# A change to a kernel

A Trainium2 kernel in raw Bass. Each change is traced through the code before it is run; then its result is given, and at the end why.

## The inputs

From the reference program:

~~~python
kernel_name = 'mk_conv_attn_hybrid_d2_conv_nhwc768_r4_7e7bc7'
~~~

The reference program's inputs, by name, type and shape:

~~~text
x: float32 [8, 32, 32, 192]
L0_conv_qkv_w: float32 [192, 576]
L0_conv_qkv_b: float32 [576]
L0_conv_proj_w: float32 [192, 192]
L0_conv_proj_b: float32 [192]
L0_conv_rel_pos_h: float32 [63, 16]
L0_conv_rel_pos_w: float32 [63, 16]
L1_attn_Wq: float32 [192, 192]
L1_attn_bq: float32 [192]
L1_attn_Wk: float32 [192, 192]
L1_attn_bk: float32 [192]
L1_attn_Wv: float32 [192, 192]
L1_attn_bv: float32 [192]
L1_ffn_W1: float32 [16, 192, 192]
L1_ffn_b1: float32 [16, 192]
L1_ffn_W2: float32 [16, 192, 192]
L1_ffn_b2: float32 [16, 192]
L1_ffn_Wg: float32 [16, 192]
L1_ffn_bg: float32 [16]
~~~

## The kernel

This version passes the check below. Parts that the changes do not touch are left out, as marked.

~~~python
from contextlib import ExitStack
import concourse.bass as bass
import numpy as np
from concourse import mybir
F32 = mybir.dt.float32
F16 = mybir.dt.float16
I32 = mybir.dt.int32
ALU = mybir.AluOpType
ACT = mybir.ActivationFunctionType
AX = mybir.AxisListType
P = 128
B, HI, WI, C = 8, 32, 32, 192
L = HI * WI
T = B * L
NH, HD = 12, 16
GH = 4
NG = NH // GH
STEPS = B * NG
CC = C // 2
KT = L // P
QH = L // 512
VW = 2 * HD
REL = HI + WI
PAIR = 2 * L
ROUNDS = T // PAIR
NCH = 3
GROUPS = 32
MAXSCALE = 64.0
E_N = 16
def make_identity(nc, pool, ident, done):
    nc.gpsimd.memset(ident[:, :], 0.0).then_inc(done, 1)
# ... lines 32 to 38 stand in the diff
    KR = RH + (8 if rel else 0)
    NA = 2 if rel else 1
    MR = 64
    BLK = QH * KT
    UNITS = GH * KT
    HALVES = 2 * UNITS
    PER_BLK = HALVES // BLK
    MAXBLK = BLK - 3
    EARLY = PER_BLK * (BLK - MAXBLK)
    ITERS = STEPS // 2
    with ExitStack() as ctx:
        def sb(n, shape, dt):
            return ctx.enter_context(nc.sbuf_tensor(f"{name}_{n}", shape, dt))
        def sem(n):
            return ctx.enter_context(nc.semaphore(f"{name}_{n}"))
        if rel:
            A = [[sb(f"qrows{i}_{c}", [KR, GH, L], F16) for c in range(NA)] for i in range(2)]
            K = [sb(f"krows{i}", [KR, GH, L], F16) for i in range(2)]
            AM = [[sb(f"qmax{i}_{h}", [P, 2, L], F16) for h in range(2)] for i in range(2)]
            KM = [sb(f"kmax{i}", [P, 2, L], F16) for i in range(2)]
        else:
            A = [[sb(f"qrows{i}", [KR, GH, L], F16)] for i in range(2)]
            K = [sb(f"krows{i}", [KR, GH, L], F16) for i in range(2)]
            AM = [[sb(f"qmax{i}", [P, 2, L], F16)] * 2 for i in range(2)]
            KM = [sb(f"kmax{i}", [P, 2, L], F16) for i in range(2)]
        V = [sb(f"v{i}", [P, KT, GH, VW], F32) for i in range(2)]
        PT = sb("probs", [P, 2, GH, 512], F32)
        MX = [sb(f"halfmax{i}", [P, UNITS, 2], F32) for i in range(2)]
        MC = sb("rowmax", [P, UNITS], F32)
        MT = sb("rowmaxT", [UNITS, P], F16)
        OT = sb("outT", [P, QH, 512], F32)
        RC = sb("recip", [P, 4 * GH, 1], F32)
        OS = sb("out", [P, QH, 4 * GH, HD], F32)
        ident = sb("ident", [P, P], F32)
        psS = ctx.enter_context(nc.psum_tensor(f"{name}_psS", [P, 4, 512], F32))
        psR = ctx.enter_context(nc.psum_tensor(f"{name}_psR", [P, 3, 512], F32))
# ... lines 75 to 77 left out
        loaded = [sem(f"loaded{i}") for i in range(2)]
        loadedm = [sem(f"loadedm{i}") for i in range(2)]
        relrow = [sem(f"relrow{c}") for c in range(2)]
        mrow = sem("mrow")
        scores = sem("scores")
        exped = sem("exped")
        pvdone = sem("pvdone")
        ring_full = sem("ring_full")
        ring_free = sem("ring_free")
# ... lines 87 to 96 stand in the diff
        SCORES, PVS, HALFS = 2 * BLK, BLK, QH
        def jobs_of(u, first, last):
            after = [[] for _ in range(BLK + 1)]
            for blk in range(BLK):
                offset, j = (1, EARLY + PER_BLK * blk) if blk < MAXBLK else (2, PER_BLK * (blk - MAXBLK))
                if not (last and u + offset >= 2):
                    after[blk] += [("max", j + i, offset) for i in range(PER_BLK)]
            if not (last and u == 1):
                after[MAXBLK].insert(2, ("rows",))
            after[KT + 2].append(("back", 0, 0))
            if not (first and u == 0):
                after[2].append(("back", -1, 1))
            if last and u == 1:
                after[BLK].append(("back", 0, 1))
            return after
        FIRST = [("max", j, 0) for j in range(HALVES)] + [("rows",)] + [("max", j, 1) for j in range(EARLY)]
        PROLOGUE = len(FIRST)
        def number(first, last):
            at, out = 0, []
            for u in range(2):
                after = []
                for js in jobs_of(u, first, last):
                    after.append([(at + n, j) for n, j in enumerate(js)])
                    at += len(js)
                out.append(after)
            return out, at
        JOBS_FIRST, N_FIRST = number(True, False)
        JOBS, N_BODY = number(False, False)
        JOBS_LAST, _ = number(False, True)
# ... lines 126 to 137 left out
        def back_number(jobs, u, which, qh):
            return next(n for js in jobs[u] for n, j in js if j[0] == "back" and j[1] == which and j[2] == qh)
        def rows_number(jobs, u):
            return next(n for n, j in jobs[u][MAXBLK] if j[0] == "rows")
        def max_of(j):
            r, half, p, qt = j % 2, j // 2 % 2, j // 4 % 2, j // 8
            return r, half, p, qt, r * 16 + p * 8 + qt
        block = ctx.enter_context(nc.Block())
        def qk(s, part, kind):
# ... lines 147 to 204 stand in the diff
                    sp.dma_start(A[buf][c][R:R + 1, :, :].rearrange("o h (t q) -> o (h t) q", q=P), MT[:, :])\
                      .then_inc(mrow, 16)
# ... lines 207 to 216 stand in the diff
                             OS[:, qh, :, :].rearrange("p (t h) d -> p t (h d)", t=4)).then_inc(stored[qh], 16)
            for qh in range(QH):
                nc.sync.sem_inc(stored[qh], 16)
# ... lines 220 to 226 stand in the diff
                        at = 64 * r + HD
                        sp.dma_start(KM[i][at:at + WI, :, :], every(onehot_dram[HI:REL, :], 2)).then_inc(const_dma, 16)
                        for half in range(2):
                            cols = slice(512 * half, 512 * half + 512)
                            sp.dma_start(KM[i][at + WI:64 * r + 64, :, cols],
                                         every(onehot_dram[16 * half:16 * half + 16, cols], 2)).then_inc(const_dma, 16)
                    kh = bass.AP(onehot_dram.tensor, onehot_dram.offset, [[L, 4], [4 * L + P, KT], [1, P]])
                    for half in range(2):
                        w, h = QR + WI * half, RH + 4 * half
                        sp.dma_start(K[i][w:w + WI, :, :], every(onehot_dram[HI:REL, :], GH)).then_inc(const_dma, 16)
                        for head in range(GH):
# ... lines 238 to 254 stand in the diff
                        store(s, 0, base, back_number(jobs, u, 0, 0))
                if more:
                    row_of_maxima(1 - u, base + rows_number(jobs, u) + 4)
                else:
                    store(s, 1, base, back_number(jobs, u, 0, 1))
            for u in range(2):
                step(0, u, JOBS_FIRST, BASE0, True, False)
            with sp.Fori(1, ITERS - 1) as i:
                for u in range(2):
                    step(i, u, JOBS, base_of(i), False, False)
            for u in range(2):
                step(ITERS - 1, u, JOBS_LAST, base_of(ITERS - 1), False, True)
            for qh in range(QH):
                sp.wait_ge(stored[qh], 16 * STEPS + 16)
        @block.tensor
        def _(pe):
            def job(jn, j, base, slot, free, buf, halves, rows):
                pe.wait_ge(ring_free, base + free)
                if j[0] == "max":
                    r, half, p, qt, _ = max_of(j[1])
                    b = (buf + j[2]) % 2
                    at = slice(64 * r, 64 * r + MR)
                    mm = nc.tensor.matmul(psR[:, slot, :], AM[b][half][at, p, P * qt:P * qt + P],
                                          KM[b][at, p, 512 * half:512 * half + 512], start=True, stop=True)
                elif j[0] == "rows":
# ... lines 280 to 287 left out
            def scores_pair(buf, kt, qh, pair, n, pairs):
                pe.wait_ge(exped, pairs + n + 1)
                for j in range(2):
                    keys, queries = slice(P * kt, P * kt + P), slice(512 * qh, 512 * qh + 512)
                    h = 2 * pair + j
                    mm = nc.tensor.matmul(psS[:, (2 * n + j) % 4, :], K[buf][:, h, keys], A[buf][kt % NA][:, h, queries],
                                          start=True, stop=True)
                mm.then_inc(scores, 1)
            def pv(buf, blk, blks, halves):
                kt, qh = blk % KT, blk // KT
                pe.wait_ge(exped, 2 * (blks + blk + 1) + 2)
                if kt == 0:
                    pe.wait_ge(otc, halves + qh + 1)
                for h in range(GH):
                    mm = nc.tensor.matmul(psO[32 * h:32 * h + 32, :], V[buf][:, kt, h, :], PT[:, blk % 2, h, :],
                                          start=(kt == 0), stop=(kt == KT - 1))
                mm.then_inc(pvdone, 1)
            def step(i, u, jobs, base, first, last, slot, free):
                s = 2 * i + u
                blks, halves = s * BLK, s * QH
                pe.wait_ge(mrow, s * (16 * NROW) + 16 * NROW)
                pe.wait_ge(loaded[u], i * (16 * NLOAD) + 16 * NLOAD)
                for blk in range(BLK):
                    kt, qh = blk % KT, blk // KT
# ... lines 312 to 318 stand in the diff
                            job(jn, j, base, slot(jn), free(jn), u, halves, s + 1)
                    def last_pv():
                        if blk >= 1:
                            pv(u, blk - 1, blks, halves)
# ... lines 323 to 330 stand in the diff
                    pv(u, BLK - 1, blks, halves)
                    for jn, j in jobs[u][BLK]:
                        job(jn, j, base, slot(jn), free(jn), u, halves, s + 1)
            pe.wait_ge(const_done, 2)
            pe.wait_ge(const_dma, CONSTS)
            pe.wait_ge(loadedm[0], 16 * NLOADM)
            for n, j in enumerate(FIRST):
                if n == HALVES + 1:
                    pe.wait_ge(loadedm[1], 16 * NLOADM)
                job(n, j, 0, first_slot(n), n + 1, 0, 0, 0)
            for u in range(2):
                step(0, u, JOBS_FIRST, BASE0, True, False, lambda n: first_slot(BASE0 + n), lambda n: n + 1)
            with pe.Fori(1, ITERS - 1) as i:
                for u in range(2):
                    step(i, u, JOBS, base_of(i), False, False, slot_of, slot_free)
            for u in range(2):
                step(ITERS - 1, u, JOBS_LAST, base_of(ITERS - 1), False, True, slot_of, slot_free)
        @block.scalar
        def _(act):
            nc.scalar.sem_inc(exped, 2)
            nc.scalar.sem_inc(otc, 1)
            def copy_out(s, qh, before):
                act.wait_ge(pvdone, s * PVS + KT * (qh + 1) + 2)
                if before is not None:
                    act.wait_ge(ring_free, before + 4)
                nc.scalar.copy(OT[:, qh, :], psO[:, :]).then_inc(otc, 1)
            def step(i, u, first, last, before):
                s = 2 * i + u
                for n in range(2 * BLK):
                    blk, pair = n // 2, n % 2
                    act.wait_ge(scores, s * SCORES + n + 1)
                    act.wait_ge(pvdone, s * PVS + blk + 1)
                    b0 = 2 * n % 4
                    nc.scalar.activation(PT[:, blk % 2, 2 * pair:2 * pair + 2, :], psS[:, b0:b0 + 2, :], ACT.Exp,
                                         scale=scale).then_inc(exped, 1)
                    if n == 1 and not (first and u == 0):
                        copy_out(s - 1, 1, before(u - 1, 1))
                    if n == 2 * KT + 1:
                        copy_out(s, 0, before(u, 0))
                if last and u == 1:
                    copy_out(s, 1, before(u, 1))
            def before_first(u, qh):
                if u == 0:
                    return None
                return BASE0 + back_number(JOBS_FIRST, 0, 0, 0) if qh == 0 else BASE0 + back_number(JOBS_FIRST, 1, -1, 1)
            def before_in(base, prior, prior_jobs, jobs):
                def f(u, qh):
                    if qh == 0:
# ... lines 379 to 383 left out
            for u in range(2):
                step(0, u, True, False, before_first)
            step_1 = before_in(base_of(1), BASE0, JOBS_FIRST, JOBS)
            for u in range(2):
                step(1, u, False, False, step_1)
            with act.Fori(2, ITERS - 1) as i:
                for u in range(2):
                    step(i, u, False, False, before_in(base_of(i), base_of(i - 1), JOBS, JOBS))
            for u in range(2):
                step(ITERS - 1, u, False, True,
                     before_in(base_of(ITERS - 1), base_of(ITERS - 2), JOBS, JOBS_LAST))
        @block.vector
        def _(dve):
            nc.vector.sem_inc(pvdone, 2)
            nc.vector.sem_inc(ring_free, 3)
            def job(jn, j, base, slot, buf, steps):
                dve.wait_ge(ring_full, base + jn + 1)
                if j[0] == "max":
                    r, half, p, qt, unit = max_of(j[1])
                    mx = MX[(buf + j[2]) % 2]
                    nc.vector.tensor_reduce(mx[:, unit, half:half + 1], psR[:, slot, :], AX.X, ALU.max)\
                        .then_inc(ring_free, 1)
                    if j[1] == HALVES - 1:
                        dve.wait_ge(ring_free, base + jn + 4)
                        nc.vector.tensor_tensor(MC[:, :], mx[:, :, 0], mx[:, :, 1], ALU.max).then_inc(maxed, 1)
                elif j[0] == "rows":
                    if steps is not None:
                        dve.wait_ge(mrow, steps * (16 * NROW) + 16 * NROW)
                    nc.vector.tensor_scalar(MT[:, :], psR[0:UNITS, slot, 0:P], -1.0 / MAXSCALE, None, ALU.mult)\
                        .then_inc(ring_free, 1)
                else:
                    qh, half = j[2], steps * QH + j[1] * QH + j[2]
                    o = psR[:, slot, :].rearrange("p (x v) -> p x v", v=VW)
                    dve.wait_ge(ring_free, base + jn + 3)
                    nc.vector.reciprocal(RC[:, :, :], o[:, :, HD:HD + 1]).then_inc(recips, 1)
                    dve.wait_ge(recips, half + 1)
                    dve.wait_ge(stored[qh], steps * 16 + (16 * j[1] + 16))
                    nc.vector.tensor_tensor(OS[:, qh, :, :], o[:, :, 0:HD], RC[:, :, :].to_broadcast([P, 4 * GH, HD]),
                                            ALU.mult).then_inc(ring_free, 1)
            for n, j in enumerate(FIRST):
                job(n, j, 0, first_slot(n), 0, None)
            def step(i, u, jobs, base, slot):
                for js in jobs[u]:
                    for jn, j in js:
                        job(jn, j, base, slot(jn), u, 2 * i + u)
            for u in range(2):
                step(0, u, JOBS_FIRST, BASE0, lambda n: first_slot(BASE0 + n))
            with dve.Fori(1, ITERS - 1) as i:
                for u in range(2):
# ... lines 433 to 439 stand in the diff
    EPS = 1e-5
    with ExitStack() as ctx:
        def sb(n, shape, dt=F32):
            return ctx.enter_context(nc.sbuf_tensor(f"{name}_{n}", shape, dt))
        def ps(n, shape):
            return ctx.enter_context(nc.psum_tensor(f"{name}_{n}", shape, F32))
        def sem(n):
            return ctx.enter_context(nc.semaphore(f"{name}_{n}"))
        XN = sb("xnT", [CC, 2, PAIR])
        QF = sb("qk", [P, NCH, PAIR])
        HL = [sb(f"half{i}", [P, NCH, PAIR], F16) for i in range(2)]
# ... lines 451 to 474 left out
        if first:
# ... lines 476 to 483 left out
            HALF = sb("half", [CC, 4])
            RS = sb("rstd", [CC, 4])
            RT = sb("relT", [P, 2, 2 * HI - 1, GH])
            RTS = [sb(f"relThalf{i}", [P, 2, 2 * HI - 1, GH], F16) for i in range(2)]
            split = sem("split")
            RH = [[sb(f"rel{g}_{i}", [P, 2, PAIR], F16) for i in range(2)] for g in range(NG)]
# ... lines 490 to 495 left out
            rst = sem("rst")
            NR = NG * 2 * (HI // RX)
# ... lines 498 to 507 left out
            HALF = sb("half", [P, NT])
# ... lines 509 to 523 left out
        NW = 16 * (6 + (1 + 2 * GH * 2 if first else 2))
        def rel_views(g, half, hw, x0, bank):
            src = psR[:, bank, :].rearrange("p (b x y) -> p b x y", b=2, x=RX)
            dst = RH[g][half][:, hw, :].rearrange("p (b h w) -> p b h w", b=2, h=HI)
            if hw == 0:
                return [dst[:, b, x0:x0 + RX, :] for b in range(2)], [src[:, b] for b in range(2)]
            return ([dst[:, b, :, x0:x0 + RX] for b in range(2)],
                    [src[:, b].rearrange("p x y -> p y x") for b in range(2)])
        block = ctx.enter_context(nc.Block())
        @block.sync
        def _(sp):
            for dst, src in ((WQK, W["wqk"].rearrange("(c p) n -> p c n", p=CC)),
                             (WV, W["wv"].rearrange("(c p) n -> p c n", p=CC)),
                             (SC, CONST["sc"])):
                sp.dma_start(dst[:], src).then_inc(wload, 16)
            with nc.allow_non_contiguous_dma(reason="biases, once"):
                sp.dma_start(BQK[:, :], W["bqk"].rearrange("(m p) -> p m", p=P)).then_inc(wload, 16)
            for t in range(2):
                sp.dma_start(BV2[:, C * t:C * t + C], W["bv"].rearrange("(o n) -> o n", o=1).to_broadcast([P, C]))\
                  .then_inc(wload, 16)
            if first:
                sp.dma_start(G[:, :], CONST["group"]).then_inc(wload, 16)
                sp.wait_ge(preset, 3)
                for r in range(2):
                    for h in range(GH):
                        for hw in range(2):
                            row = 64 * r + HD * h
                            with nc.allow_non_contiguous_dma(reason="a small table, once"):
                                sp.dma_start(RT[row:row + HD, hw, :, h], W["relT"][hw]).then_inc(wload, 16)
            else:
                sp.dma_start(WP[:], W["proj_w"].rearrange("(c p) n -> p c n", p=CC)).then_inc(wload, 16)
                sp.dma_start(BP[:, :], W["proj_b"].rearrange("(o n) -> o n", o=1).to_broadcast([P, C]))\
# ... lines 556 to 558 left out
            nc.sync.sem_inc(rst if first else x2st, 16)
            def store_half(j, m, half):
                sp.wait_ge((hi, lo)[half], j * NCH + m + 1 + half)
                nc.sync.sem_inc(gate, 1)
                for r in range(2):
                    kind, g = (2 * m + r) // NG, (2 * m + r) % NG
                    dst = QK.rearrange("(b g) i k c t -> b g i k c t", g=NG)[bass.ds(2 * j, 2), g, half, kind]
                    sp.dma_start(dst.rearrange("b c t -> c b t"), HL[half][64 * r:64 * r + 64, m, :]
                                 .rearrange("p (b t) -> p b t", b=2)).then_inc(qkst, 16)
            with sp.Fori(0, ROUNDS) as j:
                if not first:
                    for q in range(4):
                        sp.wait_ge(x2, j * NT + 4 * (q + 1) + 4)
                        nc.sync.sem_inc(gate, 1)
                        dst = X2[bass.ds(j * PAIR + q * 512, 512), :].rearrange("(t p) c -> p t c", p=P)
                        sp.dma_start(dst, X[:, 4 * q:4 * q + 4, :]).then_inc(x2st, 16)
                for m, half in ((0, 0), (0, 1), (1, 0), (1, 1), (2, 0)):
                    store_half(j, m, half)
                sp.wait_ge(vt, j * (NT // 2) + NT // 2 + 2)
                nc.sync.sem_inc(gate, 1)
                for b in range(2):
                    for g in range(NG):
                        sp.dma_start(VN[j * (2 * NG) + (b * NG + g)],
                                     VT[:, b * KT:b * KT + KT, GH * g:GH * g + GH, :]).then_inc(vst, 16)
                if first:
                    for g in range(NG):
                        sp.wait_ge(rlo, j * NR + (NR // NG) * (g + 1) + 4)
# ... lines 586 to 593 stand in the diff
                    store_half(j, NCH - 1, 1)
# ... lines 595 to 601 stand in the diff
        def _(pool):
            nc.gpsimd.memset(HALF[:, :], -0.5).then_inc(preset, 1)
            if first:
                nc.gpsimd.memset(RT[:, :, :, :], 0.0).then_inc(preset, 1)
            else:
                make_identity(nc, pool, ident, made)
            pool.wait_ge(wload, NW)
            pool.wait_ge(preset, 3 if first else 2)
            with pool.Fori(0, ROUNDS) as j:
                if first:
                    pool.wait_ge(xnorm, j * PIECES + 1)
                    nc.gpsimd.sem_inc(gate, 1)
                    src = IN[:, bass.ds(j * PAIR, PAIR)].rearrange("(c p) t -> p c t", p=CC)
                    pool.dma_start(X[:, :, :], src).then_inc(xload, 16)
                    pool.wait_ge(dchain, j * DC + DC)
                    nc.gpsimd.tensor_tensor(RS[:, :], VE[:, :], HALF[:, :], ALU.pow).then_inc(rsq, 1)
                else:
# ... lines 619 to 621 left out
                    for b in range(2):
                        for g in range(NG):
                            pool.dma_start(O[:, KT * b:KT * b + KT, GH * HD * g:GH * HD * g + GH * HD],
                                           ON[j * (2 * NG) + (b * NG + g)].rearrange("(t p) c -> p t c", p=P))\
                                .then_inc(oload, 16)
                    pool.dma_start(X[:, :, :], IN[bass.ds(j * PAIR, PAIR), :].rearrange("(t p) c -> p t c", p=P))\
# ... lines 628 to 636 left out
        def _(pe):
# ... lines 638 to 642 left out
            def group_mean(n, j, src):
                pe.wait_ge(dchain, j * DC + (2, 6)[n])
                nc.tensor.matmul(psR[0:CC, n, 0:4], G[:, :], src, start=True, stop=True).then_inc(gps, 1)
# ... lines 646 to 668 left out
            def round_of(j, last):
                ahead = first and not last
# ... lines 671 to 706 left out
                if first:
                    n = 0
                    for g in range(NG):
# ... lines 710 to 713 left out
                        for hw in range(2):
                            for x0 in range(0, HI, RX):
                                pe.wait_ge(rlo, j * NR + (n + 1))
                                o = psR[:, n % 4, :].rearrange("p (b x y) -> p b x y", b=2, x=RX)
                                for x in range(RX):
                                    xx = x0 + x
                                    for i, (part, of) in enumerate(((0, 0), (0, 1), (1, 0))):
                                        table = RTS[part][r:r + 64, hw, HI - 1 - xx:2 * HI - 1 - xx, :]
                                        mm = nc.tensor.matmul(o[:, :, x, :], table.rearrange("p k h -> p (k h)"),
                                                              q[of][:, :, xx, :] if hw == 0 else q[of][:, :, :, xx],
# ... lines 724 to 729 left out
            with pe.Fori(0, ROUNDS - 1) as j:
                round_of(j, False)
            round_of(ROUNDS - 1, True)
        @block.scalar
        def _(act):
# ... lines 735 to 741 left out
            with act.Fori(0, ROUNDS) as j:
# ... lines 743 to 761 left out
                for m in range(NCH + 1):
                    for q in range(PAIR // 512 if m < NCH else 0):
                        act.wait_ge(qps, j * (4 * NCH) + (n + 1))
                        nc.scalar.activation(QF[:, m, 512 * q:512 * q + 512], psQ[:, n % 2, :], ACT.Identity,
                                             bias=BQK[:, m:m + 1], scale=1.0).then_inc(qf, 1)
                        n += 1
                    if m == 1:
                        act.wait_ge(qkst, j * 192 + 16)
                    if m > 0:
                        act.wait_ge(qf, j * (4 * NCH) + (4 * m + 2))
# ... lines 772 to 778 stand in the diff
                            for x0 in range(0, HI, RX):
                                act.wait_ge(rps, j * NR + (n + 1))
                                dst, src = rel_views(g, 0, hw, x0, n % 4)
                                for b in range(2):
                                    a = nc.scalar.copy(dst[b], src[b])
                                a.then_inc(rhi, 1)
                                n += 1
        @block.vector
        def _(dve):
# ... lines 788 to 804 left out
            def channel_moments(j):
                dve.wait_ge(xload, j * 16 + 16)
                for k in range(4):
                    c, b = k % 2, k // 2
                    for h in range(2):
                        t = b * L + 512 * h
# ... lines 811 to 825 left out
            def group_norm(j):
                dve.wait_ge(rsq, j + 1)
                dve.wait_ge(vt, j * (NT // 2) + 2)
                for k in range(4):
                    c, b = k % 2, k // 2
                    nc.vector.tensor_scalar(XN[:, c, b * L:b * L + L], X[:, c, b * L:b * L + L], GM[:, k:k + 1],
                                            RS[:, k:k + 1], ALU.subtract, ALU.mult).then_inc(xnorm, 1)
            def residual_and_norm(j):
                dve.wait_ge(xb, j + 1)
                for q in range(NT // 4 + 1):
                    tiles = range(4 * q, 4 * q + 4)
                    at = j * (3 * NT // 4) + 3 * q
                    if q < NT // 4:
# ... lines 839 to 845 left out
                        dve.wait_ge(st, at + 1)
# ... lines 847 to 850 left out
                        dve.wait_ge(st, at + 2)
# ... lines 852 to 858 left out
            def low_half(j, m, tokens=slice(0, PAIR)):
                dve.wait_ge(hi, j * NCH + m + 1)
                dve.wait_ge(qkst, j * 192 + 16)
                half = nc.vector.scalar_tensor_tensor(HL[1][:, m, tokens], QF[:, m, tokens], SC[:, m:m + 1],
# ... lines 863 to 867 left out
            def round_of(j, last):
                ahead = first and not last
# ... lines 870 to 877 left out
                for n in range(NT // 2):
# ... lines 879 to 883 left out
                    nc.vector.tensor_tensor(
                        VT[:, 2 * n:2 * n + 2, :, 0:HD].rearrange("p t h d -> p (t h) d"),
                        psV[:, n % 2, 0:2 * C].rearrange("p (x d) -> p x d", d=HD),
                        BV2[:, :].rearrange("p (x d) -> p x d", d=HD), ALU.add).then_inc(vt, 1)
                if not first:
                    low_half(j, 1)
                else:
                    n = 0
                    for g in range(NG):
                        for hw in range(2):
                            for x0 in range(0, HI, RX):
                                if n % 4 == 3 and n // 4 < PAIR // 512:
                                    at = 512 * (n // 4)
                                    low_half(j, NCH - 1, slice(at, at + 512))
                                dve.wait_ge(rhi, j * NR + (n + 1))
                                dst, src = rel_views(g, 1, hw, x0, n % 4)
                                high, _ = rel_views(g, 0, hw, x0, n % 4)
                                for b in range(2):
                                    a = nc.vector.tensor_tensor(dst[b], src[b], high[b], ALU.subtract)
# ... lines 903 to 913 left out
            with dve.Fori(0, ROUNDS - 1) as j:
                round_of(j, False)
            round_of(ROUNDS - 1, True)
# ... lines 917 to 921 left out
def route(nc, name, X2, ON, WG, BG, X3, SLOTS, TILES):
    NT = PAIR // P
    EPS = 1e-5
    with ExitStack() as ctx:
# ... lines 926 to 929 left out
        def sem(n):
            return ctx.enter_context(nc.semaphore(f"{name}_{n}"))
# ... lines 932 to 938 left out
        HALF = sb("half", [P, NT, 1])
# ... lines 940 to 954 left out
        TRI = sb("before", [P, P])
# ... lines 956 to 977 left out
        load = [sem(f"load{i}") for i in range(2)]
# ... lines 979 to 1006 left out
        def _(sp):
# ... lines 1008 to 1022 left out
            for u in range(2):
                sp.wait_ge(x3st[u], ROUNDS // 2 * 16 + 16)
# ... lines 1025 to 1065 left out
        def _(pe):
            pe.wait_ge(made, NMADE)
            pe.wait_ge(wload, 32)
            def logits_and_ranks(i, u, last):
                b, XM = i * 2 + u, XMs[u]
                pe.wait_ge(nm, b * NM + 5 + NM0)
                for t in range(NT):
                    if t % 2 == 0:
                        pe.wait_ge(xts, b * (NT // 2) + (t // 2 + 1))
                    for c in range(2):
                        at = 2 * P * (t % 2) + P * c
# ... lines 1077 to 1093 left out
            pe.wait_ge(ch, ROUNDS * CH)
# ... lines 1095 to 1100 left out
        def _(act):
            nc.scalar.sem_inc(xts, 4)
            def load_round(i, u):
# ... lines 1104 to 1108 left out
                for h in range(2):
                    for g in range(NG):
                        act.dma_start(Os[u][:, KT * h:KT * h + KT, GH * HD * g:GH * HD * g + GH * HD],
                                      ON[b * (2 * NG) + (h * NG + g)].rearrange("(t p) c -> p t c", p=P))\
                           .then_inc(load[u], 16)
                act.dma_start(Xs[u][:, :, 0:C], X2[bass.ds(b * PAIR, PAIR), :].rearrange("(t p) c -> p t c", p=P))\
                   .then_inc(load[u], 16)
# ... lines 1116 to 1129 left out
        def _(dve):
# ... lines 1131 to 1134 left out
            def normalise(i, u):
# ... lines 1136 to 1142 left out
                dve.wait_ge(load[u], i * 112 + 112)
# ... lines 1144 to 1199 left out
            def step(at, ins):
                ins.then_inc(fin, 1)
                dve.wait_ge(fin, at)
            dve.wait_ge(fin, 1)
            step(2, nc.vector.tensor_scalar(NTi[:, :], psC[0:E_N, 0:1], float(P - 1), None, ALU.add))
            step(3, nc.vector.tensor_scalar(NTi[:, :], NTi[:, :], 7, None, ALU.arith_shift_right))
            step(4, nc.vector.tensor_copy(NTe[:, :], NTi[:, :]))
            step(5, nc.vector.tensor_copy(NTB[:, :], NTe[:, :].to_broadcast([E_N, P])))
            dve.wait_ge(fin, 6)
            step(7, nc.vector.tensor_copy(END[:, :], psK[:, 0:E_N]))
            step(8, nc.vector.tensor_scalar(GE[:, :], END[:, :], JP[:, :], None, ALU.is_le))
            step(9, nc.vector.tensor_tensor(GEE[:, :], GE[:, :], END[:, :], ALU.mult))
            step(10, nc.vector.tensor_reduce(TL[:, 0:1], GE[:, :], AX.X, ALU.add))
            step(11, nc.vector.tensor_reduce(START[:, :], GEE[:, :], AX.X, ALU.max))
            step(12, nc.vector.tensor_tensor(START[:, :], JP[:, :], START[:, :], ALU.subtract))
            step(13, nc.vector.tensor_scalar(START[:, :], START[:, :], float(P), None, ALU.mult))
            step(14, nc.vector.tensor_scalar(BASE[:, :], TL[:, 0:1], float(CAP), None, ALU.mult))
            step(15, nc.vector.tensor_tensor(TL[:, 1:2], START[:, :], BASE[:, :], ALU.add))
            step(16, nc.vector.tensor_scalar(TL[:, 0:1], TL[:, 0:1], float(E_N - 1), None, ALU.min))
            dve.wait_ge(fin, 17)
            step(18, nc.vector.tensor_copy(TR[:, :], psC[0:2, 0:P]))
def experts(nc, name, X3, SLOTS, TILES, W1, B1, W2, B2, OUT):
# ... lines 1222 to 1225 left out
    with ExitStack() as ctx:
# ... lines 1227 to 1230 left out
        def sem(n):
            return ctx.enter_context(nc.semaphore(f"{name}_{n}"))
# ... lines 1233 to 1267 left out
        def load_slots(eng, j0, j1, done):
            with eng.Fori(j0, j1) as j:
                first = eng.value_load(TLs[0:1, 1, bass.ds(j, 1)], min_val=0, max_val=LIST - P)
                with nc.allow_non_contiguous_dma(reason="a slot to each partition"):
                    eng.dma_start(IXA[:, bass.ds(j, 1)], SLOTS[bass.ds(first, P), :]).then_inc(done, 16)
# ... lines 1273 to 1320 left out
        def _(pe):
# ... lines 1322 to 1324 left out
            def turn(dst, src, done):
                for c in range(2):
                    mm = nc.tensor.transpose(dst[0:CC, P * c:P * c + P], src[:, CC * c:CC * c + CC], ident[:, :])
                mm.then_inc(done, 1)
            def layer(dst, xT, w, e, done):
                for c in range(2):
                    k = CC + c
                    mm = nc.tensor.matmul(dst[:, 0:C], xT[0:k, c, :], w[0:k, c, bass.ds(e, 1), :]
                                          .rearrange("p o n -> p (o n)"), start=(c == 0), stop=(c == 1))
                mm.then_inc(done, 1)
# ... lines 1335 to 1359 left out
        def _(act):
# ... lines 1361 to 1366 left out
            def to_sbuf(dst, src, done):
                nc.scalar.copy(dst[0:CC], src[0:CC, 0:2 * P].rearrange("p (c t) -> p c t", c=2)).then_inc(done, 1)
# ... lines 1369 to 1397 left out
                        nc.vector.tensor_scalar(XM[:, p, :], XG[:, q, 0:C], XG[:, q, C:C + 1], XG[:, q, C + 1:CM],
                                                ALU.subtract, ALU.mult).then_inc(xm, 1)
                    if k >= 4:
                        m = k - 4
                        dve.wait_ge(yp, n + (m + 1 + 2))
                        dve.wait_ge(free, n + (m + 1))
                        nc.vector.tensor_tensor(Y[:, m % NB, :], psY[:, m % 2, 0:C], XG[:, m % NB, 0:C], ALU.add)\
                            .then_inc(ys, 1)
def hybrid_block(nc, a, out):
# ... lines 1407 to 1413 stand in the diff
    QK2 = dram("qk2", (STEPS, 2, 2, GH * HD, L), F16)
    VN2 = dram("v2", (STEPS, P, KT, GH, VW))
    O2 = dram("attn2", (STEPS, L, GH * HD))
    X3 = dram("x3", (T, CM))
    SLOTS = dram("slots", (LIST, 1), I32)
# ... lines 1419 to 1430 stand in the diff
def constants():
    t = np.arange(L)
    onehot = np.zeros((REL + 2, L), np.float16)
    onehot[t // WI, t] = 1
    onehot[HI + t % WI, t] = 1
    onehot[REL] = MAXSCALE
    c = np.arange(CC)
    n = C // GROUPS
    group = ((c[:, None] // n == c[None, :] // n) / n).astype(np.float32)
    rows = np.arange(NCH)[None, :] * P + np.arange(P)[:, None]
    sc1 = np.where(rows < C, 1.0, HD ** -0.5).astype(np.float32)
    return {"onehot": onehot, "group": group, "sc1": sc1, "sc2": np.ones((P, NCH), np.float32)}
def kernel(**inputs):
    import concourse.bacc as _bacc
    from concourse.bass_utils import run_bass_kernel_spmd as _run
    i = {k: np.asarray(v) for k, v in inputs.items()}
    x = i["x"].reshape(T, C)
    qkv_w, qkv_b = i["L0_conv_qkv_w"], i["L0_conv_qkv_b"]
    given = {
        "x": x, "xT": x.T,
        "c_wqk": qkv_w[:, :2 * C], "c_bqk": qkv_b[:2 * C], "c_wv": qkv_w[:, 2 * C:], "c_bv": qkv_b[2 * C:],
        "relT": np.stack([i["L0_conv_rel_pos_h"][::-1].T, i["L0_conv_rel_pos_w"][::-1].T]),
        "proj_w": i["L0_conv_proj_w"], "proj_b": i["L0_conv_proj_b"],
        "a_wqk": np.concatenate([i["L1_attn_Wq"], i["L1_attn_Wk"]], 1),
        "a_bqk": np.concatenate([i["L1_attn_bq"], i["L1_attn_bk"]]),
# ... lines 1456 to 1463 left out
    for name, a in given.items():
        a = np.ascontiguousarray(a)
# ... lines 1466 to 1470 left out
    return r.results[0]["out_0"].reshape(B, HI, WI, C)
~~~

## The check

Each version is built for the chip and then run in the instruction-level simulator with its race detector on. The run must end, and the outputs must be finite and agree with the reference within bounds. A version can fail by a data race, a semaphore race, a deadlock, NaN or inf, wrong values, a read of memory that it has not written, or a refusal by the build. The simulator fills memory that was never written with NaN and refuses most reads of bytes that still belong to an earlier tile.

## Change 1, to the kernel above

~~~diff
--- before.py
+++ after.py
@@ -32,7 +32,7 @@
     pool.wait_ge(done, 1)
     nc.gpsimd.affine_select(out=ident[:, :], in_=ident[:, :], compare_op=ALU.not_equal, fill=1.0,
                             base=0, pattern=[[-1, P]], channel_multiplier=1).then_inc(done, 1)
-def attention(nc, name, rel, scale, QK, RL, VN, OD, onehot_dram):
+def attention(nc, name, rel, scale, QK, RL, RLH, VN, OD, onehot_dram):
     QR = (3 if rel else 4) * HD
     R = QR + (2 * WI if rel else 0)
     RH = R + 1
@@ -87,10 +87,11 @@
         maxed = sem("maxed")
         otc = sem("otc")
         recips = sem("recips")
+        paced = sem("paced")
         stored = [sem(f"stored{i}") for i in range(QH)]
         TERMS = ((0, 0), (0, 1), (1, 0)) if rel else ((0, 0), (0, 1), (1, 0), (1, 1))
-        NLOAD = (NA * (3 + 2 + 2) + 3 + 1) if rel else 2 * 4 + 1
-        NLOADM = 2 * (3 + 3 + 1) if rel else 2 * 2 * 4
+        NLOAD = ((NA + 1) * 3 + NA * 3 + 2) if rel else 2 * 4 + 2
+        NLOADM = 2 * (2 + 2 + 3) if rel else 2 * 2 * 4
         NROW = NA
         CONSTS = 16 * 2 * (17 if rel else 1)
         NREL = 6
@@ -147,58 +148,77 @@
             return QK[s, part, kind].rearrange("(h d) t -> d h t", h=GH)
         def qk_pair(s, part, kind, r):
             return QK[s, part, kind].rearrange("(r p d) t -> r d p t", p=2, r=2)[r]
-        def rel_rows_of(s, half, hw):
-            return RL[s, half, hw].rearrange("(k h) t -> k h t", h=GH)
-        def rel_pair(s, hw, r, k0, k1):
-            return RL[s, 0, hw].rearrange("(k r p) t -> r k p t", p=2, r=2)[r][k0:k1]
+        def rel_w(s, half):
+            return RL[s, half].rearrange("(k h) t -> k h t", h=GH)
         @block.gpsimd
         def _(pool):
-            def load(s, buf):
-                def one(dst, src):
-                    pool.dma_start(dst, src).then_inc(loaded[buf], 16)
-                for n, (pq, pk) in enumerate(TERMS):
-                    at = slice(HD * n, HD * n + HD)
-                    for c in range(NA):
-                        one(A[buf][c][at, :, :], qk(s, pq, 0))
-                    one(K[buf][at, :, :], qk(s, pk, 1))
+            def load_terms(s, buf, n):
+                at = slice(HD * n, HD * n + HD)
+                for c in range(NA):
+                    pool.dma_start(A[buf][c][at, :, :], qk(s, TERMS[n][0], 0)).then_inc(loaded[buf], 16)
+                pool.dma_start(K[buf][at, :, :], qk(s, TERMS[n][1], 1)).then_inc(loaded[buf], 16)
+            def load_rel(s, buf, c, half):
+                w, h = QR + WI * half, RH + 4 * half
+                pool.dma_start(A[buf][c][w:w + WI, :, :], rel_w(s, half)).then_inc(loaded[buf], 16)
+                if half == 0:
+                    pool.dma_start(A[buf][c][RH:RH + 8, :, :], RLH[s, c].rearrange("i (k h) t -> (i k) h t", h=GH))\
+                        .then_inc(loaded[buf], 16)
+            def load_values(s, buf, part):
+                x = slice(KT // 2 * part, KT // 2 * part + KT // 2)
+                pool.dma_start(V[buf][:, x, :, :], VN[s][:, x, :, :]).then_inc(loaded[buf], 16)
+            def load_max_terms(s, buf, r, n):
+                of = slice(64 * r + HD * n, 64 * r + HD * n + HD)
+                pool.dma_start(AM[buf][0][of, :, :], qk_pair(s, TERMS[n][0], 0, r)).then_inc(loadedm[buf], 16)
+                pool.dma_start(KM[buf][of, :, :], qk_pair(s, TERMS[n][1], 1, r)).then_inc(loadedm[buf], 16)
+            def load_max_rel(s, buf, r, half):
+                am, at = AM[buf][half], 64 * r
+                if half == 1:
+                    pool.dma_start(am[at:at + HD, :, :], qk_pair(s, 0, 0, r)).then_inc(loadedm[buf], 16)
+                pool.dma_start(am[at + HD:at + HD + WI, :, :],
+                               RL[s, 0].rearrange("(k r p) t -> r k p t", p=2, r=2)[r]).then_inc(loadedm[buf], 16)
+                pool.dma_start(am[at + HD + WI:at + 64, :, :],
+                               RLH[s].rearrange("x i (k r p) t -> i r x k (p t)", p=2, r=2)[0, r, 4 * half:4 * half + 4])\
+                    .then_inc(loadedm[buf], 16)
+            def load_maxima(s, buf, blk):
                 if rel:
-                    for half in range(2):
-                        w, h = QR + WI * half, RH + 4 * half
-                        for c in range(NA):
-                            one(A[buf][c][w:w + WI, :, :], rel_rows_of(s, half, 1))
-                            one(A[buf][c][h:h + 4, :, :], rel_rows_of(s, half, 0)[4 * c:4 * c + 4])
-                one(V[buf][:, :, :, :], VN[s])
+                    if blk == 0:
+                        load_max_terms(s, buf, 0, 0)
+                        load_max_terms(s, buf, 1, 0)
+                    elif blk < 5:
+                        load_max_rel(s, buf, blk % 2, (blk - 1) // 2)
+                elif blk < 8:
+                    load_max_terms(s, buf, blk % 2, blk // 2)
+            def load(s, buf, blk):
+                if rel:
+                    if blk in (5, 6, 7):
+                        load_terms(s, buf, blk - 5)
+                    elif blk in (8, 9, 10, 11):
+                        load_rel(s, buf, blk % 2, (blk - 8) // 2)
+                elif blk in (8, 9, 10, 11):
+                    load_terms(s, buf, blk - 8)
+                if blk in (12, 13):
+                    load_values(s, buf, blk - 12)
             make_identity(nc, pool, ident, const_done)
-            load(0, 0)
-            def step(s, u):
-                pool.wait_ge(pvdone, s * PVS + 2)
-                load(s + 1, 1 - u)
+            for blk in range(BLK):
+                load_maxima(0, 0, blk)
+            for blk in range(BLK):
+                load_maxima(1, 1, blk)
+            for blk in range(BLK):
+                load(0, 0, blk)
+            pool.wait_ge(ring_free, HALVES + 4)
+            def step(s, u, last):
+                for blk in range(BLK):
+                    pool.wait_ge(pvdone, s * PVS + blk + 2)
+                    nc.gpsimd.sem_inc(paced, 1)
+                    if not last:
+                        load_maxima(s + 2, u, blk)
+                    load(s + 1, 1 - u, blk)
             with pool.Fori(0, ITERS - 1) as i:
                 for u in range(2):
-                    step(2 * i + u, u)
-            step(STEPS - 2, 0)
+                    step(2 * i + u, u, False)
+            step(STEPS - 2, 0, True)
         @block.sync
         def _(sp):
-            def max_loads(s, buf):
-                out = []
-                for r in range(2):
-                    at = 64 * r
-                    if rel:
-                        for half in range(2):
-                            am = AM[buf][half]
-                            out.append((am[at:at + HD, :, :], qk_pair(s, 0, 0, r)))
-                            out.append((am[at + HD:at + HD + WI, :, :], rel_pair(s, 1, r, 0, WI)))
-                            out.append((am[at + HD + WI:at + 64, :, :], rel_pair(s, 0, r, 16 * half, 16 * half + 16)))
-                        out.append((KM[buf][at:at + HD, :, :], qk_pair(s, 0, 1, r)))
-                    else:
-                        for n, (pq, pk) in enumerate(TERMS):
-                            of = slice(at + HD * n, at + HD * n + HD)
-                            out.append((AM[buf][0][of, :, :], qk_pair(s, pq, 0, r)))
-                            out.append((KM[buf][of, :, :], qk_pair(s, pk, 1, r)))
-                return out
-            def load(parts, done):
-                for dst, src in parts:
-                    sp.dma_start(dst, src).then_inc(done, 16)
             def row_of_maxima(buf, free):
                 sp.wait_ge(ring_free, free)
                 for c in range(NA):
@@ -207,10 +227,9 @@
             def rel_rows(s, buf, blk):
                 c, kt, qh = blk % 2, blk % KT, blk // KT
                 sp.wait_ge(scores, s * SCORES + 2 * (blk - 2) + 2)
-                for half in range(2):
-                    sp.dma_start(A[buf][c][RH + 4 * half:RH + 4 * half + 4, :, 512 * qh:512 * qh + 512],
-                                 rel_rows_of(s, half, 0)[4 * kt:4 * kt + 4, :, 512 * qh:512 * qh + 512])\
-                      .then_inc(relrow[c], 16)
+                cols = slice(512 * qh, 512 * qh + 512)
+                sp.dma_start(A[buf][c][RH:RH + 8, :, cols],
+                             RLH[s, kt].rearrange("i (k h) t -> (i k) h t", h=GH)[:, :, cols]).then_inc(relrow[c], 16)
             def store(s, qh, base, n):
                 sp.wait_ge(ring_free, base + n + 4)
                 sp.dma_start(OD[s, 512 * qh:512 * qh + 512, :].rearrange("(t p) c -> p t c", p=P),
@@ -220,7 +239,6 @@
             def every(rows, n):
                 k, t = rows.shape
                 return rows.rearrange("k (o t) -> k o t", o=1).to_broadcast([k, n, t])
-            load(max_loads(0, 0), loadedm[0])
             for i in range(2):
                 if rel:
                     for r in range(2):
@@ -238,17 +256,13 @@
                             sp.dma_start(K[i][h:h + 4, head, :].rearrange("k (x t) -> k x t", t=P), kh)\
                               .then_inc(const_dma, 16)
                 sp.dma_start(K[i][R:R + 1, :, :], every(onehot_dram[REL:REL + 1, :], GH)).then_inc(const_dma, 16)
-            load(max_loads(1, 1), loadedm[1])
             row_of_maxima(0, HALVES + 4)
             def step(i, u, jobs, base, first, last):
                 s = 2 * i + u
-                more, more2 = not (last and u == 1), not last
-                sp.wait_ge(pvdone, s * PVS + 2)
-                bulk = max_loads(s + 2, u) if more2 else []
+                more = not (last and u == 1)
                 for blk in range(BLK):
                     if rel and blk % KT < KT - 2:
                         rel_rows(s, u, blk + 2)
-                    load(bulk[2 * blk:2 * blk + 2], loadedm[u])
                     if blk == 4 and not (first and u == 0):
                         store(s - 1, 1, base, back_number(jobs, u, -1, 1))
                     if blk == KT + 4:
@@ -312,7 +326,7 @@
                     if blk == MAXBLK and not last:
                         pe.wait_ge(loadedm[u], i * (16 * NLOADM) + 32 * NLOADM)
                     if rel and kt >= 2:
-                        pe.wait_ge(relrow[blk % 2], s * (32 * NREL) + 32 * (3 * qh + kt // 2))
+                        pe.wait_ge(relrow[blk % 2], s * (16 * NREL) + 16 * (3 * qh + kt // 2))
                     js = jobs[u][blk]
                     def some(part):
                         for jn, j in part:
@@ -323,8 +337,8 @@
                         elif not (first and u == 0):
                             pv(1 - u, BLK - 1, blks - BLK, halves - QH)
                     scores_pair(u, kt, qh, 0, 2 * blk, 2 * blks)
+                    scores_pair(u, kt, qh, 1, 2 * blk + 1, 2 * blks)
                     some(js[:2])
-                    scores_pair(u, kt, qh, 1, 2 * blk + 1, 2 * blks)
                     last_pv()
                     some(js[2:])
                 if last and u == 1:
@@ -433,7 +447,7 @@
                     step(i, u, JOBS, base_of(i), slot_of)
             for u in range(2):
                 step(ITERS - 1, u, JOBS_LAST, base_of(ITERS - 1), slot_of)
-def project(nc, name, first, IN, W, CONST, QK, VN, RL=None, ON=None, X2=None):
+def project(nc, name, first, IN, W, CONST, QK, VN, RL=None, RLH=None, ON=None, X2=None):
     NT = PAIR // P
     assert NCH == 3
     RX = 8
@@ -586,8 +600,10 @@
                         nc.sync.sem_inc(gate, 1)
                         for half in range(2):
                             for b in range(2):
-                                dst = RL[j * (2 * NG) + (b * NG + g), half].rearrange("w c t -> c w t")
-                                sp.dma_start(dst, RH[g][half][:, :, b * L:b * L + L]).then_inc(rst, 16)
+                                s = j * (2 * NG) + (b * NG + g)
+                                sp.dma_start(RLH[s].rearrange("x i c t -> i x c t")[half],
+                                             RH[g][half][:, 0, b * L:b * L + L]).then_inc(rst, 16)
+                                sp.dma_start(RL[s, half], RH[g][half][:, 1, b * L:b * L + L]).then_inc(rst, 16)
                         if g == NG // 2:
                             store_half(j, NCH - 1, 1)
                 else:
@@ -595,7 +611,7 @@
             sp.wait_ge(qkst, ROUNDS * 192 + 16)
             sp.wait_ge(vst, ROUNDS * 96 + 16)
             if first:
-                sp.wait_ge(rst, ROUNDS * 192 + 16)
+                sp.wait_ge(rst, ROUNDS * 384 + 16)
             else:
                 sp.wait_ge(x2st, ROUNDS * 64 + 16)
         @block.gpsimd
@@ -772,7 +788,7 @@
                         nc.scalar.activation(HL[0][:, m - 1, :], QF[:, m - 1, :], ACT.Identity,
                                              scale=SC[:, m - 1:m]).then_inc(hi, 1)
                 if first:
-                    act.wait_ge(rst, j * 192 + 16)
+                    act.wait_ge(rst, j * 384 + 16)
                     n = 0
                     for g in range(NG):
                         for hw in range(2):
@@ -1407,7 +1423,8 @@
     def dram(n, shape, dt=F32):
         return nc.dram_tensor(n, shape, dt, kind=DRAM_KIND).ap()
     QK1 = dram("qk1", (STEPS, 2, 2, GH * HD, L), F16)
-    RL1 = dram("rel1", (STEPS, 2, 2, P, L), F16)
+    RL1 = dram("rel1", (STEPS, 2, P, L), F16)
+    RLH1 = dram("relh1", (STEPS, KT, 2, 4 * GH, L), F16)
     VN1 = dram("v1", (STEPS, P, KT, GH, VW))
     O1 = dram("attn1", (STEPS, L, GH * HD))
     X2 = dram("x2", (T, C))
@@ -1419,12 +1436,12 @@
     TILES = dram("tiles", (2, P), I32)
     const = {"group": a["group"], "sc": a["sc1"]}
     project(nc, "p1", True, a["xT"], {"wqk": a["c_wqk"], "bqk": a["c_bqk"], "wv": a["c_wv"], "bv": a["c_bv"],
-                                      "relT": a["relT"]}, const, QK1, VN1, RL=RL1)
-    attention(nc, "a1", True, 1.0, QK1, RL1, VN1, O1, a["onehot"])
+                                      "relT": a["relT"]}, const, QK1, VN1, RL=RL1, RLH=RLH1)
+    attention(nc, "a1", True, 1.0, QK1, RL1, RLH1, VN1, O1, a["onehot"])
     const = {"group": a["group"], "sc": a["sc2"]}
     project(nc, "p2", False, a["x"], {"wqk": a["a_wqk"], "bqk": a["a_bqk"], "wv": a["a_wv"], "bv": a["a_bv"],
                                       "proj_w": a["proj_w"], "proj_b": a["proj_b"]}, const, QK2, VN2, ON=O1, X2=X2)
-    attention(nc, "a2", False, 1.0 / float(np.sqrt(C)), QK2, None, VN2, O2, a["onehot"])
+    attention(nc, "a2", False, 1.0 / float(np.sqrt(C)), QK2, None, None, VN2, O2, a["onehot"])
     route(nc, "r", X2, O2, a["wg"], a["bg"], X3, SLOTS, TILES)
     experts(nc, "e", X3, SLOTS, TILES, a["w1"], a["b1"], a["w2"], a["b2"], out)
 DRAM_KIND = "Internal"
~~~

### Trace

1. Hunks in order.
- `attention` gains the `RLH` argument.
- Semaphore `paced` is added, `NLOAD` gets new values, and `NLOADM` is written differently with the same value.
- All bulk loads move to gpsimd in slices per `blk`. They write `A`, `K`, `V`, `AM`, `KM` and increment `loaded`, `loadedm`.
- sync loses `max_loads`, `load` and its `pvdone` wait.
- `rel_rows` becomes one DMA with 16 on `relrow`, and the tensor wait is rescaled.
- The second `scores_pair` moves ahead of `some(js[:2])`.
- `project` writes `RLH` (hw=0) and `RL` (hw=1), with `rst` at 384 per round.
- `hybrid_block` declares `rel1` and `relh1` and passes them on.

2. Constants. STEPS=24, ITERS=12, BLK=16, KT=8, QH=2, UNITS=32, HALVES=64. With rel: QR=48, R=112, RH=113, KR=121, NA=2. Without rel: QR=R=64, NA=1.

3. Does `NLOAD` match the loads issued? With rel, blk 5, 6, 7 issue `load_terms` with 3 DMAs each, 9 in all. Blk 8 to 11 give (c,half) = (0,0),(1,0),(0,1),(1,1) with 2,2,1,1 DMAs, 6 in all. Blk 12 and 13 give one each. The total is 17, and `(NA + 1) * 3 + NA * 3 + 2` = 17. Without rel, four `load_terms` give 8, plus 2 is 10, equal to `2 * 4 + 2`.

4. `NLOADM`. With rel, blk 0 gives 4 DMAs. Blk 1 to 4 give (r,half) = (1,0),(0,0),(1,1),(0,1) with 2,2,3,3, so 10. The sum is 14 = 2*(2+2+3). `AM[buf][0]` gets its q rows from `load_max_terms` and `AM[buf][1]` from the `half == 1` branch, so both are filled. Without rel, blk 0 to 7 cover r 0,1 and n 0..3, giving 16.

5. Can `load_maxima(2, 0)` overwrite `AM[0]` while the prologue reads it? At s=0, blk=0 the `pvdone` wait is 2, met by the initial increment. The line before the loop is `pool.wait_ge(ring_free, HALVES + 4)`, i.e. 68. With the initial 3, 65 jobs are freed: all 64 max jobs of buffer 0 and the rows job. Each vector release followed `ring_full` from the matmul. The remaining FIRST jobs use buffer 1, so that closes for buffer 0.

6. Could that wait deadlock? Those 65 jobs need `loadedm[0]`, the constants and the identity, all issued by gpsimd or sync before any wait on this value. The wait for `loadedm[1]` comes at n=65, and its loads are also already issued.

7. Middle trip, s=5, u=1. Gpsimd waits 80+blk+2. At blk 0 that is 82: every `pv` of steps 0 to 4 is finished. `AM[1]`, holding step 5's data, was read at step 3 (offset 2) and at step 4 blk 0 to 12 (offset 1). The tensor engine issued those ahead of `pv` 15 of step 4, and matmuls complete in program order as the Trainium skill's "TensorE: Matmul & The Clock Gate" states. `load(6, 0)` writes `A[0]`, `K[0]`, `V[0]`, last read at step 4, and the same count covers them.

8. Do the loads arrive without a cycle? At blk 13 of step s the tensor engine waits `loadedm[u]` for i+2 batches: the initial one, i from earlier steps, and this one. The last slice is blk 7 at most, which needs 7 `pv` groups; by then groups 0 to 11 are issued. `loaded` for s+1 needs the blk 13 slice, i.e. 13 groups of step s, all issued before step s+1 begins. The final gpsimd step is 22, which loads 23 and no maxima. The loop over 11 iterations ends with `load_maxima(23, 1)`, and the tensor wait stops under `not last`.

9. Is any count on `loaded` or `loadedm` reachable by a mix of batches? A second batch on `loadedm[0]` starts only after step 5's wait, when batch one had been consumed. Later batches on one semaphore lie two steps apart, with the blk 13 wait between. `loaded[b]` batches are separated by the `pvdone` of a step whose start waited for the full batch. `paced` has no waiter.

10. What did sync's removed `pvdone` wait protect? It guarded the `AM`/`KM` loads that left with it. `rel_rows(s, u, blk + 2)` still waits for `scores` at s*32+2*blk+2, both pairs of the block that last used `A[u][c]`. `row_of_maxima` and `store` keep their `ring_free` waits. Row 112 is disjoint from gpsimd's rows 0 to 111 and 113 to 120.

11. `relrow`: parity 0 gets kt 2, 4, 6 for each qh, six DMAs per step, 96. The wait is s*96 + 16*(3*qh + kt//2): 16, 32, 48, 64, 80, 96. The DMA for kt 4 is issued after scores of kt 2, which waited for 16, so no two are in flight on one semaphore. For kt 0 and 1 `load_rel` brings all columns, the second query half too.

12. The moved `scores_pair`. At blk its second pair waits for `exped` of pair 2*blk-1. That exp needs `pvdone` s*16+blk, hence `pv` blk-3, issued two iterations before. In blk 0 the exp of the prior step's blk 15 needs its `pv` 13, issued already. The activation engine's `copy_out(s - 1, 1, ...)` at n=1 stops before n=2 until `pv` 15 of s-1, which the tensor engine issues in blk 0 after both pairs; neither pair of blk 0 needs n=2. At n=17 the copy needs `pv` 7, issued in blk 8, while the pairs of blk 8 need exps up to 15. No cycle, and psS banks remain guarded by `exped`.

13. DRAM layout. `RH` partition is 4k+h. Writing into `RLH[s]` viewed as x, c with c=16 puts it at x=k//4, c=4*(k%4)+h. Reading `"i (k h) t -> (i k) h t"` has strides 16L and 4L with k=4, so it merges to 8 rows, i landing at RH+4i as before. The max read gives x from 4*half, k 0..3, hence rows 16*half on, with i=0 and (r p) as the head. That matches the former rows. `RL` keeps only hw=1, which both `rel_w` and `load_max_rel` expect.

14. Are the DMA shapes accepted? `RLH` write: destination [8,16,1024] against source [128,1024]. Max read: source [4,4,2048] against destination [16,2,1024]. Element counts agree (131072 and 32768), and orders agree. The passing code sends [32,128] `MT` into [1,32,128], a rank difference but only by a one. The "DMA: Bandwidth & Descriptors" page of the Trainium skill warns of SBUF patterns whose later dim steps partitions; as written, both SBUF sides step partitions only in dim 0. The skill does not say what the builder demands of unequal shapes, so a residual risk stays.

15. `rst`: per round 3*2*2*2 = 24 DMAs, 384. ACT waits j*384+16 and the end waits 4*384+16, with the initial 16 included. `RLH` is entirely written: 4 rounds, 6 steps each, both halves.

16. Pool queue volume: 45 DMAs can be outstanding at the start. The "Debugging Trainium Hangs" page of the Trainium skill names too many descriptors on the Pool queue as a hang. The runs here are long, mostly 2 KiB, and no printed limit is crossed by a countable amount.

17. Weighing. No ordering or count fault was found. The riskiest new access is the gpsimd overwrite of `AM[0]`/`KM[0]` at step 0, closed by `pool.wait_ge(ring_free, HALVES + 4)`. The leftover doubt is a build refusal over the unequal DMA shapes. The forecast is that the version will pass.

Verdict before the run: it passes the check (chance of passing: 80 in 100).

### Result

The version passed the check. It also gave the right result on a Trainium2 chip.

## Why change 1 passed

A near version failed with a data race:

~~~text
RaceCondition: Single-core race (core 0)
WRITE(a1_qmax0_0) without proper synchronization with prior op READ(a1_qmax0_0) which is PE instruction #2537, but this WRITE is only synchronized with PE instructions through #2536. The current op is SDMA packets on SWDGE queue 0 (qPoolDynamic) engines 0,1,2,3,4,5,6,7,8,9,10,11,12,13,14,15 (#49 on engine 0).
Prior Instruction I-3300 :  PE Matmult wait:S[a1_ring_free]>=1 out=[dt.float32@a1_psR_set+1024:[[1536, 128], [1, 512]]] in=[dt.float16@a1_kmax0_set:[[2048, 64], [1, 512]], dt.float16@a1_qmax0_0_set:[[2048, 64], [1, 128]]] start_tensor_calc=True stop_tensor_calc=True tile_size=(64, 128) tile_position=(0, 0)  update:S[a1_ring_full]++1
[cut]
~~~

From that version to this one:

~~~diff
--- before.py
+++ after.py
@@ -88,4 +88,5 @@
         otc = sem("otc")
         recips = sem("recips")
+        paced = sem("paced")
         stored = [sem(f"stored{i}") for i in range(QH)]
         TERMS = ((0, 0), (0, 1), (1, 0)) if rel else ((0, 0), (0, 1), (1, 0), (1, 1))
@@ -205,7 +206,9 @@
             for blk in range(BLK):
                 load(0, 0, blk)
+            pool.wait_ge(ring_free, HALVES + 4)
             def step(s, u, last):
                 for blk in range(BLK):
                     pool.wait_ge(pvdone, s * PVS + blk + 2)
+                    nc.gpsimd.sem_inc(paced, 1)
                     if not last:
                         load_maxima(s + 2, u, blk)
~~~

The riskiest move puts the refill of `AM[0]` and `KM[0]` on gpsimd. At s=0, blk 0, `load_maxima(s + 2, u, blk)` overwrites buffers that the FIRST jobs read. The loop's `pool.wait_ge(pvdone, s * PVS + blk + 2)` asks for 2 there, which `nc.vector.sem_inc(pvdone, 2)` supplies before any `pv`, so it orders no read.

`pool.wait_ge(ring_free, HALVES + 4)` does. 68 less the initial 3 is 65 releases: 64 max jobs and the rows job. Each release follows a `ring_full` wait, so those matmuls have read their operands.

The near version lacks this wait and `paced`. Its message names a Pool-queue WRITE to `a1_qmax0_0` against a PE READ waiting `ring_free` >= 1, the value that `job(n, j, 0, first_slot(n), n + 1, 0, 0, 0)` gives for n=0. The write is likely `load_max_terms(s, buf, 0, 0)` of step 2. The run does not separate the effect of the wait from that of `paced`, which has no printed waiter.

In the starting kernel sync issued this load after `row_of_maxima(0, HALVES + 4)`, hence after the same count. Moving it to another queue lost that order. The rule, from the message and the code, is that a write needs a wait or a barrier covering every earlier reader on another engine. From step 1 on, `pvdone` counts real `pv` groups issued after the reads.

The trace in hindsight. The forecast was right. Step 5 decided it: it found that the `pvdone` wait of 2 is met by the initial increment and closed the overwrite with 68 - 3 = 65 releases. Step 7 carried the later steps. Step 10 did not record that sync's old `row_of_maxima(0, HALVES + 4)` had given the moved load its order. The result settles step 14's doubt about DMAs with unequal shapes, which the build accepted, and step 16's doubt about Pool queue volume, since the chip run ended with the right result. The trace treated `paced` only as a semaphore without a waiter; its separate effect is not run.

To carry over. When a buffer refill moves to another engine's queue, list the waits that preceded it on the old queue, and evaluate the new queue's first wait with the initial increments included; one met from the start protects no prologue reader.
